# Graph layer: mean of node and edge messages per destination, with normalisation

A Trainium2 kernel in raw Bass, and a series of changes to it. Each change is traced through the code, then its result is given.

The kernel sums edge rows per destination node and counts source nodes per destination, then turns both into normalised outputs in groups of 250 nodes. The sync queue loads blocks of 2048 edges into a ring of three `edges` buffers, and the Pool queue gathers index windows and, for a few blocks, rows of `x` into `x_gathered`. The tensor engine multiplies each block by one-hot matrices from the vector engine (`sum_windows`, then `place_windows`) and makes 25 fills of count banks a round; the scalar engine copies windows and normalises finished groups. The tensor, vector and scalar engines walk one static list of slots, with blocks, rounds and finishes placed in it at build time. Semaphores such as `l1_done`, `bank_filled`, `rows_in`, `fin_mm` and `msg_added` order the producers and consumers, and violated assumptions about the edges are counted in `viol` and lead to a fallback path.

## The inputs

The reference program's inputs, by name, type and shape:

~~~text
x: float32 [6250, 128]
src: int32 [206250]
dst: int32 [206250]
edge_attr_128: float32 [206250, 128]
L0_gnn_W_node: float32 [128, 128]
L0_gnn_b_node: float32 [128]
L0_gnn_W_edge: float32 [128, 128]
L0_gnn_b_edge: float32 [128]
L0_gnn_W_msg: float32 [128, 128]
L0_gnn_b_msg: float32 [128]
~~~

## The kernel

This version passes the check below. Parts that the changes do not touch are left out, as marked.

~~~python
from contextlib import ExitStack
import concourse.bass as bass
from concourse import mybir
ALU = mybir.AluOpType
ACT = mybir.ActivationFunctionType
AX = mybir.AxisListType
F32 = mybir.dt.float32
BF16 = mybir.dt.bfloat16
I32 = mybir.dt.int32
P = 128
D = 128
EPS = 1e-5
SUP = 2048
Q = 4
J = 4
QE = SUP // Q
TILES = Q * J
W = 32
WE = 125
PB = 125
NB = 250
BATCH = 25
SEGS = 5
FILL = 5
FILLS = 5
ROUND_FILLS = SEGS * FILLS
G0 = 7
FIRST = 27
LEAD = 5
EDGE_SLOTS = 3
ONEHOT_SLOTS = 3
COUNT_BANKS = 3
GX = 3
XBLOCKS = 13
X_COLS = 2000
X_LONG = 950
X_TILES = 24
X_LEAD = 10
X_PACE = 1.5
BLOCK = 128
JOBS = 2
NEAR = 3
NEAR_L = 275
FAR = 1.0e5
FB = 1024
def gnn_layer(nc, x, src, dst, edge_attr, w_node, b_node, w_edge, b_edge, w_msg, b_msg, out):
    N = x.shape[0]
    E = edge_attr.shape[0]
    NS = -(-E // SUP)
    FULL = NS - 1
    REPEATED = SUP - (E - FULL * SUP)
    GROUPS = N // NB
    ROUNDS = GROUPS - GX
    B_ROUNDS = GROUPS - G0
    XB = -(-N // P)
    KEYS = 2 * XB
    KPAD = -(-KEYS // 4) * 4
    CHUNKS = N // PB
    N0 = G0 * NB
    SE_COLS = NS * 64 - 80
    NEAR_HIGH = (36, 188)
    JOB_K = (30, 14)
    JOB_N = (N0 + NEAR * NB, 0)
    JOB_L = (1375, 750)
    JOB_DVE = (13, 4)
    JOB_ROWS = (B_ROUNDS - NEAR, G0 - GX)
    JOB_ROUND = (NEAR, B_ROUNDS)
    LOWEST = ((33, -220), (30, -60))
    HIGHEST = ((33, 358), (36, 188))
    SCRATCH, SCRATCH_SAFE = 4800, 51
    TAIL = E - JOB_K[0] * 33 - 175
    PARTS = 3 * XB
    assert JOB_N[0] + PB * JOB_K[0] == N and PB * JOB_K[1] == N0 and N % NB == 0 and NEAR_HIGH[0] * 2 + NEAR_HIGH[1] <= NEAR_L
    assert all(HIGHEST[k][0] * (JOB_K[k] - 1) + HIGHEST[k][1] <= JOB_L[k] for k in range(JOBS))
    assert SE_COLS >= N + P - 1 and FILL * KEYS <= 512 and NS <= P and KEYS <= KPAD
    assert all(E % n == 0 for n in JOB_L + (NEAR_L,)) and E % WE == 0 and E < 2 ** 24
    SLOTS = LEAD + ROUNDS * SEGS
    SLOTS_B, SLOTS_A, DEGREES = 9, 17, 13
    group_of = [G0 + m if m < B_ROUNDS else GX + m - B_ROUNDS for m in range(ROUNDS)]
    XSEG = 3
    x_round = [6 + k + (k >= XBLOCKS // 2) for k in range(XBLOCKS)]
    x_slot = [LEAD + SEGS * m + XSEG for m in x_round]
    ordered = [FIRST + i if FIRST + i < NS else FIRST + i - NS + XBLOCKS for i in range(NS - XBLOCKS)]
    PAIRS = -(-(NS - XBLOCKS - LEAD) // 2)
    sup_of, blocks_at, ordered_by, items_by, item_of = [], [], [0], [0], []
    for u in range(SLOTS):
        m, s = divmod(u - LEAD, SEGS)
        pairs = -(-PAIRS * (2 * m + (s >= 2) + (s >= 4)) // (2 * ROUNDS))
        due = u + 1 if u < LEAD else min(NS - XBLOCKS, LEAD + 2 * pairs)
        blocks_at.append(list(range(len(sup_of), len(sup_of) + due - ordered_by[-1])))
        sup_of += ordered[ordered_by[-1]:due]
        item_of += [(t, None) for t in blocks_at[u]]
        ordered_by.append(due)
        if u in x_slot:
            assert not blocks_at[u]
            k = x_slot.index(u)
            blocks_at[u].append(len(sup_of))
            item_of += [(len(sup_of), None), (len(sup_of), k)]
            sup_of.append(k)
        items_by.append(len(item_of))
    ITEMS = len(item_of)
    items_at = [range(items_by[u], items_by[u + 1]) for u in range(SLOTS)]
    first_item = [min(v for v in range(ITEMS) if item_of[v][0] == t) for t in range(NS)]
    last_item = [max(v for v in range(ITEMS) if item_of[v][0] == t) for t in range(NS)]
    slot_of = [next(u for u in range(SLOTS) if t in blocks_at[u]) for t in range(NS)]
    assert x_round[-1] < B_ROUNDS + 2 and sorted(sup_of) == list(range(NS)) and max(len(ts) for ts in blocks_at) <= 2 and ITEMS == NS + XBLOCKS
    X_DONE = [5, 9, 13]
    finishes = [(LEAD + SEGS * (m + 2) + (3 if m == 0 else 0) if m < ROUNDS - 2 else SLOTS, m, None) for m in range(ROUNDS)]
    for i in range(GX):
        u = x_slot[X_DONE[i] - 1] + SEGS
        finishes.append((u if u not in x_slot else u - SEGS + 3, None, i))
    finishes.sort(key=lambda f: f[0])
    finish_slot = [f[0] for f in finishes]
    finish_of = {m: n for n, (u, m, i) in enumerate(finishes) if m is not None}
    finished = [i if m is None else group_of[m] for u, m, i in finishes]
    finish_at = {u: n for n, u in enumerate(finish_slot) if u < SLOTS}
    assert not any(blocks_at[u] for u in finish_at) and len(finish_at) == GROUPS - 2
    ZERO_FIN = 1 + max(n for n, g in enumerate(finished) if g * NB < X_COLS + X_LONG and (g + 1) * NB > X_COLS)
    ZERO_X = finish_slot[ZERO_FIN - 1] + 1
    assert ZERO_X < x_slot[0] and X_COLS >= N0 + P and (GX - 1) * NB + 322 + P <= X_LONG
    LIMIT_B = (37.6, 3.75)
    LIMIT_A = (5.3, 4.0)
    LIMIT_X = (3.0, 2.0)
    for u, m, i in finishes:
        done = FIRST + ordered_by[u]
        if m is None:
            assert LIMIT_X[0] + LIMIT_X[1] * (2 * i + 1) <= X_DONE[i]
        elif m < B_ROUNDS:
            assert LIMIT_B[0] + LIMIT_B[1] * m <= done or done >= NS, m
        else:
            assert done == NS + FIRST - XBLOCKS or LIMIT_A[0] + LIMIT_A[1] * group_of[m] <= done - NS + XBLOCKS, (m, done)
    x_fill = [[int(x_round[k] * ROUND_FILLS + XSEG * FILLS - X_LEAD - X_PACE * (TILES - 1 - i)) for i in range(TILES)] for k in range(XBLOCKS)]
    pool_loads = sorted([(ROUND_FILLS * (m - 3) + 10, 0, m) for m in range(NEAR, ROUNDS)] + [(x_fill[k][i], 1, k * TILES + i) for k in range(XBLOCKS) for i in range(TILES)])
    with ExitStack() as ctx:
        def sb(name, shape, dt=F32):
            return ctx.enter_context(nc.sbuf_tensor(name, shape, dt))
        def psum(name):
            return ctx.enter_context(nc.psum_tensor(name, [P, 512], F32))
        def sem(name):
            return ctx.enter_context(nc.semaphore(name))
        starts_dram = nc.dram_tensor("starts_dram", [N + 1], F32).ap()
        sums_e = sb("sums_e", [P, SE_COLS])
        group_x = sb("group_x", [P, 2, NB])
        x_hi = sb("x_hi", [P, XB, D], BF16)
        x_rest = sb("x_rest", [P, XB, D])
        SECOND = -(-N // 16) * 16
        region = sb("region", [P, 2 * SECOND])
        counts = [region[:, k * SECOND:k * SECOND + XB * NB // 2].bitcast(BF16).rearrange("p (b n) -> p b n", b=XB) for k in range(2)]
        place_at = [0, SECOND]
        def early(half, n, dt=F32):
            at = place_at[half]
            place_at[half] += n
            assert place_at[half] <= (half + 1) * SECOND
            piece = region[:, at:at + n]
            return piece.bitcast(dt) if dt != F32 else piece
        win_near = [early(1 if r == 2 else 0, NEAR_L, I32) for r in range(NEAR)]
        penalty = early(0, 1024)
        before_words = [early(0, TILES * PB // 2, BF16) for k in range(NEAR)]
        dst_nat = early(1, SUP, I32)
        rel_nat = early(1, SUP // 2, BF16)
        win_b = sums_e[:, SCRATCH:SCRATCH + JOB_L[0]].bitcast(I32)
        before_words += [early(1, TILES * PB // 2, BF16)] * JOBS
        weights = early(1, 3 * D).rearrange("p (n d) -> p n d", n=3)
        unsorted = early(1, SUP // 2, BF16)
        JUNK = 290
        x_gathered = sb("x_gathered", [P, X_TILES, D])
        spare = x_gathered[:, :, :].rearrange("p t d -> p (t d)")
        win_a = spare[:, 4 * JUNK:4 * JUNK + JOB_L[1]].bitcast(I32)
        x_index = sb("x_index", [P, XBLOCKS, TILES], I32)
        base_x = sb("base_x", [1, XBLOCKS], I32)
        win_of = (win_b, win_a)
        rows_words = spare[0:64, TILES * D:TILES * D + 1010]
        edges = sb("edges", [P, EDGE_SLOTS, TILES, D])
        onehot = sb("onehot", [P, ONEHOT_SLOTS, TILES, W])
        win_sb = sb("win_sb", [P, 2, D])
        place = sb("place", [P, 2, P])
        row_hot = sb("row_hot", [P, 2, BATCH, P], BF16)
        key_hot = sb("key_hot", [P, 2, BATCH, KPAD], BF16)
        row4 = sb("row4", [P, 2, PB, 4], BF16)
        key4 = sb("key4", [P, 2, PB, 4], BF16)
        rel_col = sb("rel_col", [P, TILES, NS], BF16)
        base_int = sb("base_int", [1, NS], I32)
        pos = sb("pos", [P, NS])
        before_hot = [words.rearrange("p (j n) -> p j n", j=TILES) for words in before_words]
        act_junk = [spare[:, k * JUNK:(k + 1) * JUNK].bitcast(BF16) for k in range(2)]
        dve_junk = [spare[:, (2 + k) * JUNK:(3 + k) * JUNK].bitcast(BF16) for k in range(2)]
        is_last = sb("is_last", [P, 1])
        first_f = sb("first_f", [P, Q])
        last_f = sb("last_f", [P, 1])
        base_nat = sb("base_nat", [P, 1])
        qoff = sb("qoff", [P, Q])
        block_first = sb("block_first", [P, TILES])
        lent = sb("lent", [P, 4 * P])
        words = early(0, NEAR * P)
# ... lines 195 to 214 left out
        edge_total = sb("edge_total", [1, 1])
        group_rows = [rows_words[0:JOB_ROWS[k], k * (NB + 2):k * (NB + 2) + NB + 1] for k in range(JOBS)]
        chunk_rows = rows_words[0:CHUNKS, JOBS * (NB + 2):JOBS * (NB + 2) + PB + 1]
        deg_rows = rows_words[0:CHUNKS, JOBS * (NB + 2) + PB + 1:JOBS * (NB + 2) + 2 * PB + 1]
        limit_x = sb("limit_x", [2 * GX, 1])
        limit = [sb(f"limit{k}", [JOB_ROWS[k], 1]) for k in range(JOBS)]
        first_slot = sb("first_slot", [PB, 3, ROUNDS])
# ... lines 222 to 266 left out
        fb_deg = region[:, SECOND:SECOND + N]
        fb_edges = edges[:, 0, 0:8, :]
        fb_gathered = edges[:, 1, 0:8, :]
        fb_line = edges[:, 1, 8:10, :].rearrange("p t d -> p (t d)")
        fb_hot = edges[:, 2, :, :].rearrange("p t d -> p (t d)")[:, 0:8 * NB].rearrange("p (j n) -> p j n", j=8)
        fb_dst = sb("fb_dst", [P, 8], I32)
        fb_src = sb("fb_src", [P, 8], I32)
# ... lines 274 to 281 left out
        FIN = 256
# ... lines 283 to 320 left out
        early_done = sem("early_done")
        src_index_ready = sem("src_index_ready")
        x_hi_ready = sem("x_hi_ready")
        x_rest_ready = sem("x_rest_ready")
        x_ready = sem("x_ready")
        dve_chain = sem("dve_chain")
        edge_in = [sem(f"edge_in{k}") for k in range(EDGE_SLOTS)]
        onehot_ready = sem("onehot_ready")
        place_ready = sem("place_ready")
        l1_done = sem("l1_done")
        win_copied = sem("win_copied")
        l2_done = sem("l2_done")
        added = sem("added")
        passed = sem("passed")
        x_index_in = sem("x_index_in")
        rows_in = [sem(f"rows_in{k}") for k in range(2)]
        win_in = [sem(f"win_in{k}") for k in range(3)]
        key_step = sem("key_step")
        keys_ready = sem("keys_ready")
        keys_turned = sem("keys_turned")
        keys_spread = sem("keys_spread")
        hots_ready = sem("hots_ready")
        bank_filled = sem("bank_filled")
        bank_moved = sem("bank_moved")
        x_mm = sem("x_mm")
        x_taken = sem("x_taken")
        resid_in = [sem(f"resid_in{k}") for k in range(2)]
        fin_mm = sem("fin_mm")
        msg_added = sem("msg_added")
        biased = sem("biased")
        stats_done = sem("stats_done")
# ... lines 352 to 356 left out
        out_done = [sem(f"out_done{k}") for k in range(2)]
        viol_ready = sem("viol_ready")
        viol_summed = sem("viol_summed")
        flag_ready = sem("flag_ready")
# ... lines 361 to 377 left out
        fb_out = sem("fb_out")
        edge_rows = [edge_attr[s * SUP:(s + 1) * SUP, :] if s < FULL else edge_attr[E - SUP:E, :] for s in range(NS)]
        x_groups = x.rearrange("(g h p) d -> g p h d", h=2, p=PB)
        out_groups = out.rearrange("(g h p) d -> g p h d", h=2, p=PB)
        x_bf = x_rest[:, :, :].rearrange("p b d -> p (b d)").bitcast(BF16).rearrange("p (b d h) -> p b d h", d=D, h=2)
        FBFULL = E // FB
        FBN = FBFULL + 1
        FBREP = FB - (E - FBFULL * FB)
        def halves(words):
            both = words.bitcast(BF16).rearrange("p (n h) -> p n h", h=2)
            return both[:, :, 0], both[:, :, 1]
        def window(k, i):
            return max(0, LOWEST[k][0] * i + LOWEST[k][1]), HIGHEST[k][0] * i + HIGHEST[k][1]
        block = ctx.enter_context(nc.Block())
        @block.sync
        def _(sp):
            sp.wait_ge(tail_set, 1)
            sp.dma_start(win_b[PB - 1:PB, 0:E - TAIL], dst[TAIL:E].rearrange("(a b) -> a b", a=1)).then_inc(tail_in, 16)
            def load_edges(t):
                if t >= EDGE_SLOTS:
                    sp.wait_ge(l1_done, first_item[t - EDGE_SLOTS] + 1)
                sp.dma_start(edges[:, t % EDGE_SLOTS, :, :].rearrange("p (q j) d -> p q (j d)", q=Q),
                             edge_rows[sup_of[t]].rearrange("(q p j) d -> p q (j d)", q=Q, j=J)).then_inc(edge_in[t % EDGE_SLOTS], 16)
            def load_small():
                for k, a in enumerate((w_node, w_edge, w_msg)):
                    sp.dma_start(weights[:, k, :], a).then_inc(small_in, 16)
                for k, a in enumerate((b_node, b_edge)):
                    sp.dma_start(bias_col[:, k:k + 1], a.rearrange("(d a) -> d a", a=1)).then_inc(small_in, 16)
                sp.dma_start(bias_m[:, :], b_msg.rearrange("(a d) -> a d", a=1)).then_inc(small_in, 16)
# ... lines 407 to 414 left out
            def load_resid(n):
                if n >= 2:
                    sp.wait_ge(msg_added, 2 * (n - 1))
                sp.dma_start(resid[:, n % 2, :, :], x_groups[finished[n]]).then_inc(resid_in[n % 2], 16)
            def store(n):
                sp.wait_ge(y_ready, 2 * (n + 1))
                sp.dma_start(out_groups[finished[n]], y[:, n % 2, :, :]).then_inc(out_done[n % 2], 16)
# ... lines 422 to 456 left out
                def fb_load(c, edge_part, dst_part, src_part):
                    sp.wait_ge(fb_chunk_done, c + 1)
                    sp.dma_start(fb_edges, edge_part).then_inc(fb_edge_in, 16)
                    sp.dma_start(fb_dst[:, :], dst_part).then_inc(fb_col_in, 16)
                    sp.dma_start(fb_src[:, :], src_part).then_inc(fb_col_in, 16)
# ... lines 462 to 473 left out
        def _(pool):
# ... lines 475 to 488 left out
            def pass_waits():
                pool.sem_inc(passed, 1)
            def load_job(k):
                pool.wait_ge(job_ready[k], 1)
                pass_waits()
                n = PB - 1 if k == 0 else PB
                pool.indirect_dma_start(out=win_of[k][0:n, :], out_offset=None, in_=dst.rearrange("(r e) -> r e", e=JOB_L[k]),
                                        in_offset=bass.IndirectOffsetOnAxis(ap=job_idx[k][0:n, 0:1], axis=1)).then_inc(job_win_in[k], 16)
            def load_near(r):
                pool.wait_ge(near_ready[r], 1)
                pass_waits()
                pool.indirect_dma_start(out=win_near[r][0:PB, :], out_offset=None, in_=dst.rearrange("(r e) -> r e", e=NEAR_L),
                                        in_offset=bass.IndirectOffsetOnAxis(ap=near_idx[r][0:PB, 0:1], axis=1)).then_inc(near_in[r], 16)
            def load_window(m):
                pool.wait_ge(src_index_ready, m + 1 if m < NEAR else NEAR + sum(1 for r in JOB_ROUND if m >= r))
                if m >= 3:
                    pool.wait_ge(keys_ready, m - 2)
                pass_waits()
                pool.indirect_dma_start(out=win_src[:, m % 3, :], out_offset=None, in_=src.rearrange("(r e) -> r e", e=WE),
                                        in_offset=bass.IndirectOffsetOnAxis(ap=clipped_int[:, m:m + 1], axis=1)).then_inc(win_in[m % 3], 16)
            def split_rest(i):
                words = x_rest[:, i * 7:(i + 1) * 7, :].rearrange("p b d -> p (b d)")
                pool.wait_ge(x_hi_ready, i + 1)
                pool.tensor_tensor(words, words, x_hi[:, i * 7:(i + 1) * 7, :].rearrange("p b d -> p (b d)"), ALU.subtract).then_inc(x_rest_ready, 1)
            def split_low(i):
                words = x_rest[:, i * 7:(i + 1) * 7, :].rearrange("p b d -> p (b d)")
                pool.wait_ge(x_rest_ready, i + 1)
                lower, upper = halves(words)
                pool.tensor_tensor(lower, words, upper, ALU.subtract).then_inc(x_ready, 1)
# ... lines 518 to 524 left out
            load_window(1)
            load_near(2)
            for i in range(5, 7):
                split_rest(i)
            load_job(0)
            for i in range(3):
                split_low(i)
            load_window(2)
            load_job(1)
            for i in range(3, 7):
                split_low(i)
            def load_rows(k, i):
                if i == 0:
                    pool.wait_ge(x_index_in, 16 * XBLOCKS)
                    pool.wait_ge(src_index_ready, NEAR + JOBS)
                n = k * TILES + i
                if n == TILES:
                    pool.wait_ge(viol_ready, 1)
                if n >= X_TILES:
                    pool.wait_ge(l1_done, last_item[sup_of.index((n - X_TILES) // TILES)] + 1)
                pool.wait_ge(bank_filled, x_fill[k][i])
                pass_waits()
                pool.indirect_dma_start(out=x_gathered[:, n % X_TILES, :], out_offset=None, in_=x[:, :],
                                        in_offset=bass.IndirectOffsetOnAxis(ap=x_index[:, k, i:i + 1], axis=0)).then_inc(rows_in[k % 2], 16)
            for fill, kind, at in pool_loads:
                if kind == 0:
                    load_window(at)
                else:
                    load_rows(at // TILES, at % TILES)
            pool.wait_ge(flag_ready, 1)
            flag = pool.value_load(flag_int[0:1, 0:1], min_val=0, max_val=1)
            with pool.If(flag > 0):
                with pool.Fori(0, FBN) as c:
                    pool.wait_ge(fb_chunk_done, c + 1)
                    pool.wait_ge(fb_col_in, (c + 1) * 32)
                    pass_waits()
                    for j in range(8):
                        pool.indirect_dma_start(out=fb_gathered[:, j, :], out_offset=None, in_=x[:, :],
                                                in_offset=bass.IndirectOffsetOnAxis(ap=fb_src[:, j:j + 1], axis=0)).then_inc(fb_x_in, 16)
        @block.tensor
        def _(pe):
            def count_blocks(k):
                pe.wait_ge(before_ready, k + 1)
                for j in range(TILES):
                    mm = pe.matmul(x_ps[0][0:PB, k:k + 1], before_hot[k][0:NS, j, :], ones_bf[0:NS, 0:1], start=(j == 0), stop=(j == TILES - 1))
                mm.then_inc(counted, 1)
            count_blocks(0)
# ... lines 572 to 580 left out
            pe.transpose(misc_ps[0:1, 128:128 + NS], base_nat[0:NS, 0:1], ident[0:NS, 0:NS])
            pe.transpose(misc_ps[0:1, 256:256 + NS], last_f[0:NS, 0:1], ident[0:NS, 0:NS])
            pe.transpose(misc_ps[0:1, 384:384 + NS], first_f[0:NS, 0:1], ident[0:NS, 0:NS]).then_inc(pos_turned, 1)
            pe.wait_ge(count_taken, 1)
            count_blocks(1)
            def sum_windows(v):
                t, k = item_of[v]
                hot, bank = onehot[:, t % ONEHOT_SLOTS, :, :], win_ps[v % 2]
                pe.wait_ge(onehot_ready, t + 1)
                if v >= 2:
                    pe.wait_ge(win_copied, v - 1)
                    pe.wait_ge(added, v - 1)
                if k is None:
                    pe.wait_ge(edge_in[t % EDGE_SLOTS], 16 * (t // EDGE_SLOTS + 1))
                else:
                    pe.wait_ge(rows_in[k % 2], 16 * TILES * (k // 2 + 1))
                for j in range(J):
                    for q in range(Q):
                        rows = edges[:, t % EDGE_SLOTS, q * J + j, :] if k is None else x_gathered[:, (k * TILES + q * J + j) % X_TILES, :]
                        mm = pe.matmul(bank[q * W:(q + 1) * W, 0:D], hot[:, q * J + j, :], rows, start=(j == 0), stop=(j == J - 1))
                mm.then_inc(l1_done, 1)
            def place_windows(v):
                t, k = item_of[v]
                pe.wait_ge(win_copied, v + 1)
                pe.wait_ge(place_ready, t + 1)
                pe.matmul(l2_ps[v % 2], win_sb[:, v % 2, :], place[:, t % 2, :], start=True, stop=True).then_inc(l2_done, 1)
            def turn_weights():
                pe.wait_ge(small_in, 96)
                pe.wait_ge(count_taken, NEAR + JOBS)
                pe.transpose(x_ps[0][:, 0:D], weights[:, 2, :], ident[:, :]).then_inc(wm_turned, 1)
            def make_weights():
                pe.wait_ge(wm_ready, 1)
                for k in range(2):
                    pe.matmul(x_ps[0][:, k * D:(k + 1) * D], weights[:, k, :], wm_t, start=True, stop=True)
                pe.matmul(x_ps[0][0:PB, 2 * D:3 * D], bias_rep[:, 0:PB], wm_t, start=True, stop=False)
                pe.matmul(x_ps[0][0:PB, 2 * D:3 * D], ones[0:1, 0:PB], bias_m[:, :], start=False, stop=True).then_inc(weights_mm, 1)
            def turn_slots(k):
                rows = JOB_ROWS[k]
                pe.wait_ge(group_rows_in[k], 32)
                to = misc_ps[:, P:2 * P]
                free_misc()
                misc_slots[0] = NEAR + k + 1
                for i in range(3):
                    mm = pe.transpose(to[0:PB, i * rows:(i + 1) * rows], group_rows[k][:, i:i + NB - 1:2], ident[0:rows, 0:rows])
                mm.then_inc(slots_turned, 1)
            def turn_degrees():
                pe.wait_ge(deg_ready, 1)
                free_misc()
                pe.transpose(misc_ps[0:PB, P:P + CHUNKS], deg_rows[:, :], ident[0:CHUNKS, 0:CHUNKS]).then_inc(deg_turned, 1)
                misc_degrees[0] = 1
# ... lines 631 to 641 left out
            def turn_keys(m):
                pe.wait_ge(keys_ready, m + 1)
                free_misc()
                pe.transpose(turned_keys[0:WE, 0:PB], row_bf[:, :], ident_bf[0:PB, 0:PB])
                pe.transpose(turned_keys[0:WE, P:P + PB], key_bf[:, :], ident_bf[0:PB, 0:PB]).then_inc(keys_turned, 1)
                turns[0] += 1
            def count_fill(g, f):
                if f == 0:
                    pe.wait_ge(hots_ready, g + 1)
                fill = g * FILLS + f
                if fill >= COUNT_BANKS:
                    pe.wait_ge(bank_moved, fill - COUNT_BANKS + 1)
# ... lines 654 to 657 left out
            def apply_counts(m, piece, pieces):
                if piece == 0:
                    pe.wait_ge(bank_moved, (m + 1) * ROUND_FILLS)
                    if m == 0:
                        pe.wait_ge(x_ready, 7)
# ... lines 663 to 665 left out
                for n in range(PARTS * piece // pieces, PARTS * (piece + 1) // pieces):
                    b, part = n // 3, n % 3
                    rows = x_hi[:, b, :] if part == 0 else x_bf[:, b, :, 1 if part == 1 else 0]
                    mm = pe.matmul(x_ps[m % 2][:, 0:NB], rows, counts[m % 2][:, b, :], start=(n == 0), stop=(n == PARTS - 1))
                if piece == pieces - 1:
# ... lines 671 to 688 left out
            for u in range(SLOTS):
# ... lines 690 to 702 left out
                for f in range(FILLS):
# ... lines 704 to 723 left out
                    if f == 1 and g == DEGREES:
                        turn_degrees()
            pe.wait_ge(viol_ready, 1)
            pe.wait_ge(added, ITEMS)
            pe.matmul(l2_ps[0][0:1, 0:24], ones[:, 0:1], viol[:, :], start=True, stop=True).then_inc(viol_summed, 1)
# ... lines 729 to 757 left out
        def _(dve):
            steps = [0]
            def link(ins):
                steps[0] += 1
                ins.then_inc(dve_chain, 1)
                dve.wait_ge(dve_chain, steps[0])
            key_steps, ends, nodes = [0], [0], [0]
            def make_onehot(t):
                if t >= ONEHOT_SLOTS:
                    dve.wait_ge(l1_done, last_item[t - ONEHOT_SLOTS] + 1)
                dve.tensor_tensor(onehot[:, t % ONEHOT_SLOTS, :, :], iota_bf[:, 0:W].rearrange("p (a w) -> p a w", a=1).to_broadcast([P, TILES, W]),
                                  rel_col[:, :, sup_of[t]:sup_of[t] + 1].to_broadcast([P, TILES, W]), ALU.is_equal).then_inc(onehot_ready, 1)
            def make_place(t):
                if t >= 2:
                    dve.wait_ge(l2_done, last_item[t - 2] + 1)
                dve.tensor_scalar(place[:, t % 2, :], iota_f[:, :], pos[:, sup_of[t]:sup_of[t] + 1], None, ALU.is_equal).then_inc(place_ready, 1)
            def add_sums(v):
                t, k = item_of[v]
# ... lines 776 to 790 left out
            def make_hots(g):
# ... lines 792 to 794 left out
                if g >= 2:
                    dve.wait_ge(bank_filled, (g - 1) * FILLS)
                for hot, four, width in ((row_hot, row4, P), (key_hot, key4, KPAD)):
                    shape = [WE, BATCH, width // 4, 4]
# ... lines 799 to 803 left out
            def key_link(ins, count=1):
                key_steps[0] += 1
                ins.then_inc(key_step, 1)
# ... lines 807 to 841 left out
            def take_stats(n):
                k = n % 2
                dve.wait_ge(biased, 2 * (n + 1))
                for h in range(2):
                    dve.bn_stats(stats[:, k, h, :], y[:, k, h, :]).then_inc(stats_done, 1)
# ... lines 847 to 859 left out
            def block_counts(k):
                shape = [NS, TILES, PB]
                dve.tensor_tensor(before_hot[k][0:NS, :, :], block_first[0:NS, :].rearrange("p (j a) -> p j a", a=1).to_broadcast(shape),
                                  before_node[k][0:NS, :].rearrange("p (a n) -> p a n", a=1).to_broadcast(shape), ALU.is_lt).then_inc(before_ready, 1)
# ... lines 864 to 889 left out
            def end_job(k):
                n, kd = JOB_K[k], JOB_DVE[k]
                dve.wait_ge(node_counted, nodes[0])
                dve.wait_ge(signs_done[k], n - kd)
                link(dve.tensor_tensor(job_rel[k][:, 0:kd], job_cnt[k][:, 0:kd], job_off[k][:, 0:kd], ALU.add))
                link(dve.scalar_tensor_tensor(job_rel[k][:, kd:n], job_cnt[k][:, kd:n], 0.5, job_off[k][:, kd:n], ALU.mult, ALU.add))
                link(dve.tensor_scalar(job_start[k][:, :], job_rel[k][:, :], job_base[k][:, 1:2], None, ALU.add))
                dve.sem_inc(starts_ready[k], 1)
# ... lines 898 to 909 left out
            def check_near(r):
                limit_r = (LIMIT_B[0] + LIMIT_B[1] * r) * SUP
                dve.scalar_tensor_tensor(check_junk[0:PB, 0:3], near_cnt[r][:, :], 0.0, near_high[:, :], ALU.add, ALU.is_ge,
                                         accum_out=viol[0:PB, 8 + r:9 + r])
                link(dve.tensor_scalar(check_junk[0:PB, 64:65], near_start[r][:, 2:3], float(limit_r), None, ALU.is_gt, ALU.add,
                                       accum_out=viol[0:PB, 20 + r:21 + r]))
            def check_job(k):
# ... lines 917 to 922 left out
                link(dve.scalar_tensor_tensor(check_junk[0:PB, 64:64 + n], job_rel[k][:, :], 0.0, job_low[k][:, :], ALU.add, ALU.is_le,
                                              accum_out=viol[0:PB, 5 + 2 * k:6 + 2 * k]))
            def take_slots(r, rows, found):
                at = slice(r, r + rows)
                link(dve.tensor_copy(first_slot[:, :, at], found))
# ... lines 928 to 932 left out
                link(dve.tensor_tensor(slot_low[:, at], first_slot[:, 0, at], clipped[:, at], ALU.subtract))
            def make_slots(k):
                dve.wait_ge(slots_turned, k + 1)
                take_slots(JOB_ROUND[k], JOB_ROWS[k], misc_ps[0:PB, P:P + 3 * JOB_ROWS[k]].rearrange("p (i g) -> p i g", i=3))
# ... lines 937 to 949 left out
            def check_sorted():
                link(dve.scalar_tensor_tensor(unsorted[0:NS, 0:SUP - 1], dst_nat[0:NS, 1:SUP], 0.0, dst_nat[0:NS, 0:SUP - 1], ALU.add, ALU.is_lt, accum_out=viol[0:NS, 2:3]))
# ... lines 952 to 963 left out
            def make_degrees():
                dve.wait_ge(chunk_rows_in, 32)
                dve.tensor_scalar(check_junk[0:2 * GX, 16:17], chunk_rows[0:2 * GX, PB:PB + 1], limit_x[:, 0:1], None, ALU.is_gt, ALU.add,
                                  accum_out=viol[0:2 * GX, 13:14])
                link(dve.tensor_tensor(deg_rows[:, :], chunk_rows[:, 1:PB + 1], chunk_rows[:, 0:PB], ALU.subtract))
                dve.sem_inc(deg_ready, 1)
            def copy_degrees():
                dve.wait_ge(deg_turned, 1)
                link(dve.tensor_copy(degree[:, :], misc_ps[0:PB, P:P + CHUNKS]))
                dve.sem_inc(deg_copied, 1)
                dve.tensor_scalar(has_edge[:, :], degree[:, :], 1.0, None, ALU.min)
                link(dve.tensor_scalar(recip[:, :], degree[:, :], 1.0, None, ALU.max))
                link(dve.reciprocal(recip[:, :], recip[:, :]))
            def copy_weights():
                dve.wait_ge(weights_mm, 1)
                dve.tensor_copy(w_both[:, :, :], x_ps[0][:, 0:2 * D].rearrange("p (k d) -> p k d", k=2))
                link(dve.tensor_copy(bias_row[:, :], x_ps[0][0:PB, 2 * D:3 * D]))
                dve.sem_inc(weights_ready, 1)
# ... lines 982 to 1005 left out
            for k, (first, slope) in enumerate((LIMIT_B, LIMIT_A)):
                at = JOB_ROUND[k] if k == 0 else GX
                dve.tensor_scalar(limit[k][:, :], iota_p[0:JOB_ROWS[k], :], slope * SUP, (first + slope * at) * SUP, ALU.mult, ALU.add)
            dve.tensor_scalar(limit_x[:, :], iota_p[0:2 * GX, :], LIMIT_X[1] * SUP, LIMIT_X[0] * SUP, ALU.mult, ALU.add)
            dve.wait_ge(dst_in, 48)
            link(dve.tensor_copy(block_first[0:NS, :], dst_nat[0:NS, 0:SUP:BLOCK]))
# ... lines 1012 to 1016 left out
            for q in range(Q):
                nat, rel = dst_nat[0:NS, q * QE:(q + 1) * QE], rel_nat[0:NS, q * QE:(q + 1) * QE]
                if q < 2:
                    ins = dve.scalar_tensor_tensor(rel, nat, first_f[0:NS, q:q + 1], penalty[0:NS, q * QE:(q + 1) * QE], ALU.subtract, ALU.subtract)
                else:
                    ins = dve.tensor_scalar(rel, nat, first_f[0:NS, q:q + 1], None, ALU.subtract)
                ins.then_inc(rel_ready, 1)
                if q == 1:
                    begin_near(0)
            link(dve.tensor_scalar(base_nat[0:NS, :], first_f[0:NS, 0:1], float(SE_COLS - P), None, ALU.min))
            link(dve.tensor_scalar(qoff[0:NS, :], first_f[0:NS, :], base_nat[0:NS, 0:1], None, ALU.subtract))
            shape = [NS, Q, W]
# ... lines 1029 to 1032 left out
            dve.tensor_copy(base_int[:, :], misc_ps[0:1, 128:128 + NS])
            dve.tensor_scalar(base_x[:, :], misc_ps[0:1, 128:128 + XBLOCKS], float(X_LONG - P), float(X_COLS), ALU.min, ALU.add)
            dve.tensor_copy(check_junk[0:1, 0:NS], misc_ps[0:1, 256:256 + NS])
            link(dve.tensor_copy(pos[:, :], misc_ps[:, 0:NS]))
# ... lines 1037 to 1044 left out
            block_counts(2)
            placed, hot = [1], [2]
            for u in range(SLOTS):
                ts, g = blocks_at[u], u - LEAD
                t = ts[0] if ts else None
                n, scaled = finish_at.get(u - 1), finish_at.get(u - 2)
                if 0 <= g < SLOTS - LEAD - 1:
                    make_hots(g + 1)
                if scaled is not None:
                    make_scale(scaled)
                if n is not None:
                    add_message(n)
                if t == 1:
                    begin_near(2)
                    block_counts(3)
                    check_sorted()
                    make_keys(0)
                for v in items_at[u]:
                    add_sums(v)
                if n is not None:
                    add_bias(n)
                while ts and placed[0] < min(NS, ts[-1] + 1 + (1 if u < LEAD - 1 else 2)):
                    make_place(placed[0])
                    placed[0] += 1
                if n is not None:
                    take_stats(n)
                while ts and hot[0] < min(NS, ts[-1] + 1 + (ONEHOT_SLOTS if u >= LEAD else ONEHOT_SLOTS - 1)):
                    make_onehot(hot[0])
                    hot[0] += 1
                if n is not None:
                    take_variance(n)
                if u == 1:
                    find_near(1)
                    make_hots(0)
                if u == 3:
                    find_near(2)
                if g >= 0:
                    m, s = divmod(g, SEGS)
                    if s == (2 if m == 2 else 1) and m + 1 < ROUNDS:
                        make_keys(m + 1)
                    if g == 0:
                        begin_job(0)
# ... lines 1087 to 1091 left out
                        link(dve.tensor_copy(wm_t, x_ps[0][:, 0:D]))
                        dve.wait_ge(small_in, 96)
                        link(dve.tensor_scalar(bias_rep, ones[:, :], bias_col[:, 0:1], bias_col[:, 1:2], ALU.mult, ALU.add))
                        dve.sem_inc(wm_ready, 1)
                    if g == 3:
                        copy_weights()
                        dve.sem_inc(early_done, 1)
                    if 4 <= g < 7:
                        count_nodes(0, [0, 4, 9][g - 4], [4, 9, 13][g - 4])
                    if g == 7:
                        end_job(0)
                        count_nodes(1, 0, JOB_DVE[1])
                    if g == 9:
                        make_slots(0)
                        end_job(1)
                    if g == DEGREES:
                        make_degrees()
                        copy_degrees()
                    if g == SLOTS_A:
                        make_slots(1)
                    if g == 17:
                        for r in range(NEAR):
                            check_near(r)
                    if g == 18:
                        check_job(0)
                        check_job(1)
                    if g == 19:
                        check_slots()
                        check_limits()
                    if 20 <= g < 24:
                        check_order(g - 20)
                    if g == 24:
                        dve.sem_inc(viol_ready, 1)
            dve.wait_ge(viol_summed, 1)
            dve.tensor_scalar(totals[:, 0:1], l2_ps[0][0:1, 0:1], float(E), None, ALU.not_equal)
# ... lines 1127 to 1139 left out
            with dve.If(flag > 0):
# ... lines 1141 to 1148 left out
                def fb_chunk(c, final):
# ... lines 1150 to 1161 left out
                    with dve.Fori(0, GROUPS) as w:
# ... lines 1163 to 1172 left out
                        for to_all, bank in ((sums_e[:, 0:N], win_ps[0]), (fb_x, win_ps[1]), (fb_deg, x_ps[1])):
                            to = to_all[:, bass.ds(w * NB, NB)]
                            dve.tensor_tensor(to, to, bank[:, 0:NB], ALU.add).then_inc(fb_added, 1)
                        dve.wait_ge(fb_added, (n + 1) * 3)
                    dve.sem_inc(fb_chunk_done, 1)
                def fb_iota(h):
                    return fb_line[:, h * PB:(h + 1) * PB].rearrange("p (a n) -> p a n", a=1)
# ... lines 1180 to 1187 left out
                def fb_link(ins):
                    fb_steps[0] += 1
                    ins.then_inc(fb_step, 1)
                    dve.wait_ge(fb_step, fb_steps[0])
# ... lines 1192 to 1214 left out
        def _(act):
# ... lines 1216 to 1219 left out
            def copy_windows(v):
                act.wait_ge(l1_done, v + 1)
                if v >= 2:
                    act.wait_ge(l2_done, v - 1)
                act.copy(win_sb[:, v % 2, :], win_ps[v % 2][:, 0:D]).then_inc(win_copied, 1)
# ... lines 1225 to 1238 left out
            def send_starts(k):
                act.wait_ge(starts_ready[k], 1)
                act.dma_start(starts_dram[JOB_N[k]:JOB_N[k] + PB * JOB_K[k]].rearrange("(p k) -> p k", k=JOB_K[k]), job_start[k][:, :]).then_inc(starts_out, 16)
                if k == 0:
                    act.dma_start(starts_dram[N:N + 1].rearrange("(a b) -> a b", a=1), edge_total[:, :]).then_inc(starts_out, 16)
# ... lines 1244 to 1250 left out
            def send_near():
                act.wait_ge(src_index_ready, NEAR)
                for r in range(NEAR):
                    act.dma_start(starts_dram[N0 + r * NB:N0 + (r + 1) * NB].rearrange("(p k) -> p k", k=2), near_start[r][:, 0:2]).then_inc(near_sent, 16)
            def fetch_chunks():
                act.wait_ge(near_sent, NEAR * 16)
                act.dma_start(chunk_rows[:, 0:PB], starts_dram[0:N].rearrange("(g n) -> g n", n=PB)).then_inc(chunk_rows_in, 16)
                with nc.allow_non_contiguous_dma(reason="one column"):
                    act.dma_start(chunk_rows[:, PB:PB + 1], starts_dram[1:N + 1].rearrange("(g n) -> g n", n=PB)[:, PB - 1:PB]).then_inc(chunk_rows_in, 16)
# ... lines 1260 to 1265 left out
            def spread_keys(m):
                act.wait_ge(keys_turned, m + 1)
                if m >= 2:
                    act.wait_ge(hots_ready, SEGS * (m - 1))
                for four, at in ((row4, 0), (key4, P)):
                    ins = act.copy(four[0:WE, m % 2, :, :], turned_keys[0:WE, at:at + PB].rearrange("p (w a) -> p w a", a=1).to_broadcast([WE, PB, 4]))
                ins.then_inc(keys_spread, 1)
# ... lines 1273 to 1281 left out
            def take_x(m):
                act.wait_ge(x_mm, m + 1)
                if m >= 2:
                    act.wait_ge(fin_mm, finish_of[m - 2] + 1)
                act.copy(group_x[:, m % 2, :], x_ps[m % 2][:, 0:NB]).then_inc(x_taken, 1)
            def take_root(n):
                k = n % 2
                act.wait_ge(var_ready, 2 * (n + 1))
                act.activation(stddev[:, k, :], mean_var[:, k, :, 1], ACT.Sqrt, bias=eps_col[0:PB, 0:1]).then_inc(std_ready, 1)
            def normalize(n):
                k = n % 2
                act.wait_ge(shift_ready, n + 1)
                for h in range(2):
                    act.activation(y[:, k, h, :], y[:, k, h, :], ACT.Identity, bias=shift[:, k, h:h + 1], scale=rstd[:, k, h:h + 1]).then_inc(y_ready, 1)
# ... lines 1296 to 1301 left out
            for u in range(SLOTS):
# ... lines 1303 to 1307 left out
                if u == ZERO_X:
                    act.wait_ge(fin_mm, ZERO_FIN)
                    act.copy(sums_e[:, X_COLS:X_COLS + X_LONG], zero_col[:, 0:1].to_broadcast([P, X_LONG])).then_inc(zeroed, 1)
                if u < LEAD:
                    t = blocks_at[u][0]
# ... lines 1313 to 1362 left out
def edge_rows_at(parts, c):
    return parts[bass.ds(c, 1)].rearrange("a p j d -> (a p) j d")
def dst_rows_at(parts, c):
    return parts[bass.ds(c, 1)].rearrange("a p j -> (a p) j")
_INS = ["x", "src", "dst", "edge_attr_128", "L0_gnn_W_node", "L0_gnn_b_node", "L0_gnn_W_edge", "L0_gnn_b_edge",
        "L0_gnn_W_msg", "L0_gnn_b_msg"]
def kernel(**inputs):
# ... lines 1370 to 1375 left out
    for name in _INS:
        a = _np.ascontiguousarray(inputs[name])
        arrays[f"in_{name}_dram"] = a
        args.append(nc.dram_tensor(f"in_{name}_dram", a.shape, _mybir.dt.from_np(a.dtype), kind="ExternalInput").ap())
    out = nc.dram_tensor("out_dram", inputs["x"].shape, _mybir.dt.float32, kind="ExternalOutput").ap()
# ... lines 1381 to 1384 left out
~~~

## The check

Each version is built for the chip and then run in the instruction-level simulator with its race detector on. The run must end, and the outputs must be finite and agree with the reference within bounds. A version can fail by a data race (a PSUM bank conflict among them), a semaphore race, a deadlock, NaN or inf, wrong values, a read of memory that it has not written, or a refusal by the build. The simulator fills memory that was never written with NaN and refuses most reads of bytes that still belong to an earlier tile.

## Change 1, to the kernel above

~~~diff
--- before.py
+++ after.py
@@ -333,7 +333,7 @@
         added = sem("added")
         passed = sem("passed")
         x_index_in = sem("x_index_in")
-        rows_in = [sem(f"rows_in{k}") for k in range(2)]
+        rows_in = sem("rows_in")
         win_in = [sem(f"win_in{k}") for k in range(3)]
         key_step = sem("key_step")
         keys_ready = sem("keys_ready")
@@ -545,7 +545,7 @@
                 pool.wait_ge(bank_filled, x_fill[k][i])
                 pass_waits()
                 pool.indirect_dma_start(out=x_gathered[:, n % X_TILES, :], out_offset=None, in_=x[:, :],
-                                        in_offset=bass.IndirectOffsetOnAxis(ap=x_index[:, k, i:i + 1], axis=0)).then_inc(rows_in[k % 2], 16)
+                                        in_offset=bass.IndirectOffsetOnAxis(ap=x_index[:, k, i:i + 1], axis=0)).then_inc(rows_in, 16)
             for fill, kind, at in pool_loads:
                 if kind == 0:
                     load_window(at)
@@ -593,7 +593,7 @@
                 if k is None:
                     pe.wait_ge(edge_in[t % EDGE_SLOTS], 16 * (t // EDGE_SLOTS + 1))
                 else:
-                    pe.wait_ge(rows_in[k % 2], 16 * TILES * (k // 2 + 1))
+                    pe.wait_ge(rows_in, 16 * TILES * (k + 1))
                 for j in range(J):
                     for q in range(Q):
                         rows = edges[:, t % EDGE_SLOTS, q * J + j, :] if k is None else x_gathered[:, (k * TILES + q * J + j) % X_TILES, :]
~~~

The change replaces the two `rows_in` semaphores, chosen by `k % 2`, with one that every gather increments and whose awaited total grows with each block. Two things are to be checked: whether no gather of block k+1 can increment `rows_in` before `sum_windows` has passed its wait for block k, and whether each gather into `x_gathered` still follows the matmuls that last read its tile.

`load_rows` puts row tile `n = k * TILES + i` at `n % X_TILES`: block 0 fills tiles 0 to 15, and the first eight gathers of block 1 go to the free tiles 16 to 23. Those eight have no `l1_done` wait, since that applies from `n >= X_TILES`; `viol_ready` comes at g = 24, long before. Their `bank_filled` counts are `int(157.5 + 1.5 * i)`, 157 for i = 0 and 165 for i = 5, while block 0's slot opens after 6 * 25 + 15 = 165 fills. So six gathers of block 1 can be in flight beside block 0's sixteen.

All of them add 16 to one `rows_in`, and the tensor engine waits for 16 * 16 = 256. The Trainium skill's DMA page says that nothing orders DMAs across the 16 engines. Block 1 can supply 96 of the 256 while gathers of block 0 are outstanding.

From n = 24 each gather waits for the block whose tile it overwrites, so the second place holds. Block 0's matmuls, however, can read tiles that have not landed.

Verdict: it fails with a semaphore race.

Result: the version failed with a semaphore race.

~~~text
SemaphoreRace: PE (I-4864) waits for semaphore $165 rows_in >= 256, which can be met by Pool (I-666) (incremented it to 16), Pool (I-671) (incremented it to 32), Pool (I-682) (incremented it to 48), Pool (I-687) (incremented it to 64), Pool (I-692) (incremented it to 80), Pool (I-697) (incremented it to 96), Pool (I-702) (incremented it to 112), Pool (I-707) (incremented it to 128), Pool (I-712) (incremented it to 144), Pool (I-717) (incremented it to 160), Pool (I-722) (incremented it to 176), Pool (I-727) (incremented it to 192), Pool (I-732) (incremented it to 208), Pool (I-737) (incremented it to 224), Pool (I-742) (incremented it to 240), Pool (I-747) (incremented it to 256) and also by Pool (I-702) (incremented it to 112), Pool (I-707) (incremented it to 128), Pool (I-712) (incremented it to 144), Pool (I-717) (incremented it to 160), Pool (I-722) (incremented it to 176), Pool (I-727) (incremented it to 192), Pool (I-732) (incremented it to 208), Pool (I-737) (incremented it to 224), Pool (I-742) (incremented it to 240), Pool (I-747) (incremented it to 256), Pool (I-755) (incremented it to 272), Pool (I-760) (incremented it to 288), Pool (I-771) (incremented it to 304), Pool (I-776) (incremented it to 320), Pool (I-781) (incremented it to 336), Pool (I-786) (incremented it  [cut]
~~~

## Change 2, to the kernel above

~~~diff
--- before.py
+++ after.py
@@ -34,9 +34,6 @@
 XBLOCKS = 13
 X_COLS = 2000
 X_LONG = 950
-X_TILES = 24
-X_LEAD = 10
-X_PACE = 1.5
 BLOCK = 128
 JOBS = 2
 NEAR = 3
@@ -129,7 +126,10 @@
             assert LIMIT_B[0] + LIMIT_B[1] * m <= done or done >= NS, m
         else:
             assert done == NS + FIRST - XBLOCKS or LIMIT_A[0] + LIMIT_A[1] * group_of[m] <= done - NS + XBLOCKS, (m, done)
-    x_fill = [[int(x_round[k] * ROUND_FILLS + XSEG * FILLS - X_LEAD - X_PACE * (TILES - 1 - i)) for i in range(TILES)] for k in range(XBLOCKS)]
+    x_fill = []
+    for k in range(XBLOCKS):
+        room = (x_round[k] - x_round[k - 1] if k > 0 else 2) * ROUND_FILLS
+        x_fill.append([x_round[k] * ROUND_FILLS + XSEG * FILLS - room + 2 + (room - 6) * i // (TILES - 1) for i in range(TILES)])
     pool_loads = sorted([(ROUND_FILLS * (m - 3) + 10, 0, m) for m in range(NEAR, ROUNDS)] + [(x_fill[k][i], 1, k * TILES + i) for k in range(XBLOCKS) for i in range(TILES)])
     with ExitStack() as ctx:
         def sb(name, shape, dt=F32):
@@ -163,13 +163,13 @@
         weights = early(1, 3 * D).rearrange("p (n d) -> p n d", n=3)
         unsorted = early(1, SUP // 2, BF16)
         JUNK = 290
-        x_gathered = sb("x_gathered", [P, X_TILES, D])
+        x_gathered = sb("x_gathered", [P, TILES, D])
         spare = x_gathered[:, :, :].rearrange("p t d -> p (t d)")
         win_a = spare[:, 4 * JUNK:4 * JUNK + JOB_L[1]].bitcast(I32)
         x_index = sb("x_index", [P, XBLOCKS, TILES], I32)
         base_x = sb("base_x", [1, XBLOCKS], I32)
         win_of = (win_b, win_a)
-        rows_words = spare[0:64, TILES * D:TILES * D + 1010]
+        rows_words = sb("rows_words", [64, 1010])
         edges = sb("edges", [P, EDGE_SLOTS, TILES, D])
         onehot = sb("onehot", [P, ONEHOT_SLOTS, TILES, W])
         win_sb = sb("win_sb", [P, 2, D])
@@ -333,7 +333,7 @@
         added = sem("added")
         passed = sem("passed")
         x_index_in = sem("x_index_in")
-        rows_in = [sem(f"rows_in{k}") for k in range(2)]
+        rows_in = sem("rows_in")
         win_in = [sem(f"win_in{k}") for k in range(3)]
         key_step = sem("key_step")
         keys_ready = sem("keys_ready")
@@ -537,15 +537,12 @@
                 if i == 0:
                     pool.wait_ge(x_index_in, 16 * XBLOCKS)
                     pool.wait_ge(src_index_ready, NEAR + JOBS)
-                n = k * TILES + i
-                if n == TILES:
-                    pool.wait_ge(viol_ready, 1)
-                if n >= X_TILES:
-                    pool.wait_ge(l1_done, last_item[sup_of.index((n - X_TILES) // TILES)] + 1)
+                    if k > 0:
+                        pool.wait_ge(l1_done, last_item[sup_of.index(k - 1)] + 1)
                 pool.wait_ge(bank_filled, x_fill[k][i])
                 pass_waits()
-                pool.indirect_dma_start(out=x_gathered[:, n % X_TILES, :], out_offset=None, in_=x[:, :],
-                                        in_offset=bass.IndirectOffsetOnAxis(ap=x_index[:, k, i:i + 1], axis=0)).then_inc(rows_in[k % 2], 16)
+                pool.indirect_dma_start(out=x_gathered[:, i, :], out_offset=None, in_=x[:, :],
+                                        in_offset=bass.IndirectOffsetOnAxis(ap=x_index[:, k, i:i + 1], axis=0)).then_inc(rows_in, 16)
             for fill, kind, at in pool_loads:
                 if kind == 0:
                     load_window(at)
@@ -593,10 +590,10 @@
                 if k is None:
                     pe.wait_ge(edge_in[t % EDGE_SLOTS], 16 * (t // EDGE_SLOTS + 1))
                 else:
-                    pe.wait_ge(rows_in[k % 2], 16 * TILES * (k // 2 + 1))
+                    pe.wait_ge(rows_in, 16 * TILES * (k + 1))
                 for j in range(J):
                     for q in range(Q):
-                        rows = edges[:, t % EDGE_SLOTS, q * J + j, :] if k is None else x_gathered[:, (k * TILES + q * J + j) % X_TILES, :]
+                        rows = edges[:, t % EDGE_SLOTS, q * J + j, :] if k is None else x_gathered[:, q * J + j, :]
                         mm = pe.matmul(bank[q * W:(q + 1) * W, 0:D], hot[:, q * J + j, :], rows, start=(j == 0), stop=(j == J - 1))
                 mm.then_inc(l1_done, 1)
             def place_windows(v):
~~~

The change cuts `x_gathered` to `TILES` tiles, gives `rows_words` its own buffer, keeps one `rows_in`, and re-paces the gathers. Two things are to be checked: whether the `l1_done` wait in `load_rows` keeps each block's gathers behind the previous block's `rows_in` wait and matmuls, and whether `win_a` and the junk pieces of `spare` are finished with before the first gather.

Block k's first gather waits `l1_done` for `last_item[sup_of.index(k - 1)] + 1`. That item is block k-1's gathered one, whose matmuls come after its own `rows_in` wait. `pool_loads` keeps the order: block 0's counts run from 117 to 161, block 1's from 167 to 186, and block 0's slot opens after 165 fills. When block k's gathers start, `rows_in` therefore stands at exactly 256 * k and the wait for it has passed. The same `l1_done` wait frees all 16 tiles, and the later fifteen gathers follow it on the Pool queue.

The junk pieces end at column 4 * 290 = 1160 and `win_a` at 1910, inside the first block's 2048 columns. The first gather needs 117 fills, hence `count_fill(23, 0)` and `hots_ready` at 24. The vector engine makes those hots in slot g = 22, after `end_job(0)` at g = 7 and `end_job(1)` at g = 9 have waited for `node_counted` and `signs_done`. `rows_words` takes 4040 bytes a partition where the eight dropped tiles gave back 4096.

Verdict: it passes the check.

Result: the version passed the check.

## Change 3, on top of change 2

~~~diff
--- before.py
+++ after.py
@@ -30,10 +30,10 @@
 EDGE_SLOTS = 3
 ONEHOT_SLOTS = 3
 COUNT_BANKS = 3
-GX = 3
-XBLOCKS = 13
+GX = 2
+XBLOCKS = 9
 X_COLS = 2000
-X_LONG = 950
+X_LONG = 700
 BLOCK = 128
 JOBS = 2
 NEAR = 3
@@ -75,7 +75,7 @@
     SLOTS_B, SLOTS_A, DEGREES = 9, 17, 13
     group_of = [G0 + m if m < B_ROUNDS else GX + m - B_ROUNDS for m in range(ROUNDS)]
     XSEG = 3
-    x_round = [6 + k + (k >= XBLOCKS // 2) for k in range(XBLOCKS)]
+    x_round = [5 + 14 * k // (XBLOCKS - 1) for k in range(XBLOCKS)]
     x_slot = [LEAD + SEGS * m + XSEG for m in x_round]
     ordered = [FIRST + i if FIRST + i < NS else FIRST + i - NS + XBLOCKS for i in range(NS - XBLOCKS)]
     PAIRS = -(-(NS - XBLOCKS - LEAD) // 2)
@@ -101,7 +101,7 @@
     last_item = [max(v for v in range(ITEMS) if item_of[v][0] == t) for t in range(NS)]
     slot_of = [next(u for u in range(SLOTS) if t in blocks_at[u]) for t in range(NS)]
     assert x_round[-1] < B_ROUNDS + 2 and sorted(sup_of) == list(range(NS)) and max(len(ts) for ts in blocks_at) <= 2 and ITEMS == NS + XBLOCKS
-    X_DONE = [5, 9, 13]
+    X_DONE = [5, 9]
     finishes = [(LEAD + SEGS * (m + 2) + (3 if m == 0 else 0) if m < ROUNDS - 2 else SLOTS, m, None) for m in range(ROUNDS)]
     for i in range(GX):
         u = x_slot[X_DONE[i] - 1] + SEGS
@@ -129,7 +129,7 @@
     x_fill = []
     for k in range(XBLOCKS):
         room = (x_round[k] - x_round[k - 1] if k > 0 else 2) * ROUND_FILLS
-        x_fill.append([x_round[k] * ROUND_FILLS + XSEG * FILLS - room + 2 + (room - 6) * i // (TILES - 1) for i in range(TILES)])
+        x_fill.append([x_round[k] * ROUND_FILLS + XSEG * FILLS - room + 2 + (room - 9) * i // (TILES - 1) for i in range(TILES)])
     pool_loads = sorted([(ROUND_FILLS * (m - 3) + 10, 0, m) for m in range(NEAR, ROUNDS)] + [(x_fill[k][i], 1, k * TILES + i) for k in range(XBLOCKS) for i in range(TILES)])
     with ExitStack() as ctx:
         def sb(name, shape, dt=F32):
@@ -1065,7 +1065,7 @@
                     placed[0] += 1
                 if n is not None:
                     take_stats(n)
-                while ts and hot[0] < min(NS, ts[-1] + 1 + (ONEHOT_SLOTS if u >= LEAD else ONEHOT_SLOTS - 1)):
+                while ts and hot[0] < min(NS, ts[-1] + ONEHOT_SLOTS):
                     make_onehot(hot[0])
                     hot[0] += 1
                 if n is not None:
~~~

The change gathers two groups over nine blocks instead of three over thirteen, moves their rounds and pacing, and alters the `make_onehot` lookahead. Two things are to be checked: whether the `sums_e` columns from `X_COLS` are finished with and zeroed before the first gathered block is added, and whether `make_onehot` supplies every block that `sum_windows` needs without a circular wait on `l1_done`.

The gathered columns now run from 2000 to 2700, and `base_x` is capped at 2000 + 700 - 128, so a 128-wide placement ends at 2700. Groups 8 to 10 overlap them, which are rounds 1 to 3. Round 3 finishes in slot 30 as number 3, so `ZERO_FIN` is 4 and `ZERO_X` is 31. There the scalar engine waits `fin_mm` for 4, zeroes exactly `X_LONG` columns and signals `zeroed`, which the change leaves alone. `x_round` starts at 5, so the first gathered block stands in slot 33, as `assert ZERO_X < x_slot[0]` demands.

The new bound `ts[-1] + ONEHOT_SLOTS` makes one-hots up to block ts[-1] + 2. A slot holds at most two blocks, by the kept assert, so the next block slot's one-hots exist before the vector engine reaches it. The last one made, ts[-1] + 2, reuses the buffer of block ts[-1] - 1 and waits for that block's `last_item`. That block lies in this slot or an earlier one, and its own one-hot was made before this slot. These waits point backwards, so they form no circle.

Verdict: it passes the check.

Result: the version passed the check.

## Change 4, on top of change 3

~~~diff
--- before.py
+++ after.py
@@ -105,7 +105,7 @@
     finishes = [(LEAD + SEGS * (m + 2) + (3 if m == 0 else 0) if m < ROUNDS - 2 else SLOTS, m, None) for m in range(ROUNDS)]
     for i in range(GX):
         u = x_slot[X_DONE[i] - 1] + SEGS
-        finishes.append((u if u not in x_slot else u - SEGS + 3, None, i))
+        finishes.append((u if u not in x_slot else u + SEGS, None, i))
     finishes.sort(key=lambda f: f[0])
     finish_slot = [f[0] for f in finishes]
     finish_of = {m: n for n, (u, m, i) in enumerate(finishes) if m is not None}
~~~

The change moves a gathered group's finish from three slots after its last block to two rounds after it, where the default slot holds another gathered block. Two things are to be checked: whether the new slot holds no block and no other finish, and whether the reordered `finishes` leaves the `fin_mm` wait in `take_x` and the alternating `resid` and `y` buffers consistent across engines.

`x_slot` is 33, 38, 48, 58, 68, 73, 83, 93, 103. For i = 0, `X_DONE` gives 68 + 5 = 73, which is taken, so the finish goes to 78: round 14, segment 3. `x_round` holds 13 and 15 but not 14, and `pairs` grows only at segments 2 and 4, so no block stands there. Round finishes lie at 18 and at multiples of five, and the other gathered finish at 108. That is 21 + 2 = 23 distinct slots, `GROUPS - 2`.

After sorting, round 12 (slot 75) is number 12, the gathered group number 13 and round 13 (slot 80) number 14. `finish_of`, `finished` and `finish_at` all derive from this one list. `take_x(14)` now waits `fin_mm` for 13, which is round 12's finish, the last reader of `group_x[:, 0, :]`. `take_x(15)` still waits for 15. `load_resid(13)` waits `msg_added` for 24, finishes 0 to 11, so `resid` half 1 is free. The vector engine runs `add_message` at 79 and `make_scale` at 80, before 81 and 82 for the next finish.

Verdict: it passes the check.

Result: the version passed the check.

## Change 5, on top of change 3

~~~diff
--- before.py
+++ after.py
@@ -105,7 +105,7 @@
     finishes = [(LEAD + SEGS * (m + 2) + (3 if m == 0 else 0) if m < ROUNDS - 2 else SLOTS, m, None) for m in range(ROUNDS)]
     for i in range(GX):
         u = x_slot[X_DONE[i] - 1] + SEGS
-        finishes.append((u if u not in x_slot else u - SEGS + 3, None, i))
+        finishes.append((u if u not in x_slot else u + SEGS, None, i))
     finishes.sort(key=lambda f: f[0])
     finish_slot = [f[0] for f in finishes]
     finish_of = {m: n for n, (u, m, i) in enumerate(finishes) if m is not None}
@@ -1101,11 +1101,10 @@
                     if g == 9:
                         make_slots(0)
                         end_job(1)
-                    if g == DEGREES:
+                    if g == SLOTS_A:
+                        make_slots(1)
                         make_degrees()
                         copy_degrees()
-                    if g == SLOTS_A:
-                        make_slots(1)
                     if g == 17:
                         for r in range(NEAR):
                             check_near(r)
~~~

The change moves the vector engine's `make_degrees` and `copy_degrees` to `SLOTS_A`, after `make_slots(1)`, and moves a colliding gathered finish later. Two things are to be checked: whether `turn_degrees`, at `DEGREES` on the tensor engine, receives `deg_ready` without the vector engine first needing later `bank_filled` counts in `make_hots`, and whether `recip` and `has_edge` are written before their first use.

On the tensor engine `if f == 1 and g == DEGREES:` still calls `turn_degrees()` at g = 13, and its first line is `pe.wait_ge(deg_ready, 1)`. The printed `dve.sem_inc(deg_ready, 1)` belongs to `make_degrees`, which the vector engine now runs at `g == SLOTS_A`, 17. When the tensor engine stops it has issued no more than 13 * 5 + 2 = 67 fills.

The vector engine opens slot g = 14 with `make_hots(15)`. That call needs round 3's `row4` and `key4` from `spread_keys(3)`, and it waits `bank_filled` for 14 * 5 = 70. The count cannot pass 67 until `deg_ready` arrives, and `deg_ready` lies three slots further on in the vector engine's own stream. PE waits for DVE, and DVE waits in this call, for those keys through the scalar engine or for the fills themselves, on work that PE will not issue: the circle is closed.

`copy_degrees`, the printed writer of `recip` and `has_edge`, would come at u = 22, whereas finish 0 (slot 18) has its `add_message` at u = 19 and `make_scale` at u = 20. If either call reads them, that ordering is a second fault, but `make_hots(15)` stands ahead of both calls, so the engines stop first.

Verdict: it deadlocks.

Result: the version deadlocked.

~~~text
DeadlockException: Deadlock detected!
simulate(): machine quiescent with 7 timeline(s) still parked — deadlock:
  Core 0: DVE waits for ACT, ACT waits for PE, PE waits for DVE.
  The program has branches, so an instruction said to be still to come may never run.
  Core 0: DVE is stuck at I-12472 (EventSemaphore, just before kernel.py:796): keys_spread (Sem172) is 3 and must be >= 4. ACT I-16648 (TensorCopy, kernel.py:1267) would add 1, but comes 4 instructions after I-16642, where ACT is stuck; 19 more instructions would add to it.
  Core 0: ACT is stuck at I-16642 (TensorCopy, kernel.py:1276): bank_filled (Sem174) is 67 and must be >= 68. PE I-2698 (Matmult, kernel.py:652) would add 1, but comes 6 instructions after I-2691, where PE is stuck; 507 more instructions would add to it.
[cut]
~~~

## Change 6, to the kernel above

~~~diff
--- before.py
+++ after.py
@@ -129,7 +129,10 @@
             assert LIMIT_B[0] + LIMIT_B[1] * m <= done or done >= NS, m
         else:
             assert done == NS + FIRST - XBLOCKS or LIMIT_A[0] + LIMIT_A[1] * group_of[m] <= done - NS + XBLOCKS, (m, done)
-    x_fill = [[int(x_round[k] * ROUND_FILLS + XSEG * FILLS - X_LEAD - X_PACE * (TILES - 1 - i)) for i in range(TILES)] for k in range(XBLOCKS)]
+    x_fill = []
+    for k in range(XBLOCKS):
+        room = (x_round[k] - x_round[k - 1] if k > 0 else 2) * ROUND_FILLS
+        x_fill.append([x_round[k] * ROUND_FILLS + XSEG * FILLS - room + 2 + (room - 6) * i // (TILES - 1) for i in range(TILES)])
     pool_loads = sorted([(ROUND_FILLS * (m - 3) + 10, 0, m) for m in range(NEAR, ROUNDS)] + [(x_fill[k][i], 1, k * TILES + i) for k in range(XBLOCKS) for i in range(TILES)])
     with ExitStack() as ctx:
         def sb(name, shape, dt=F32):
~~~

The change replaces the `x_fill` formula so that each block's gathers spread over the fills since the previous gathered block, keeping the 24-tile `x_gathered` and both `rows_in` semaphores. Two things are to be checked: whether every `bank_filled` count in `x_fill` is reached before `sum_windows` waits for that block's rows, and whether the `viol_ready` and `l1_done` waits still protect each overwritten tile.

The last term of each row of `x_fill` is `x_round[k] * ROUND_FILLS + XSEG * FILLS` - 4, since -room + 2 + room - 6 = -4. Block 0 runs from 117 to 161 and its slot opens after 165 fills; block 1 runs from 167 to 186 before 190. Every count is thus reached by fills that come ahead of the block's slot. Within and between blocks the counts never fall, so `pool_loads` keeps the gathers in order.

Block 0's tiles hold the junk pieces and `win_a`, which `end_job(0)` and `end_job(1)` are done with at g = 7 and g = 9, long before 117 fills. `rows_words` lies in columns 2048 to 3058, tiles 16 to 23, first overwritten by n = 16. That gather still waits `viol_ready`, set at g = 24 after the checks, and the next seven follow it on the Pool queue. From n = 24, tile n replaces tile n - 24 and waits for the `last_item` of block (n - 24) // 16: block k-2 for i below 8, block k-1 from 8 on. Block k starts two fills after block k-1's slot opens, so Pool waits only for matmuls whose rows it has already sent. Block k+2's first gather waits for block k, so `rows_in[k % 2]` never mixes the two.

Verdict: it passes the check.

Result: the version passed the check.
